# A change to a kernel

A Trainium2 kernel in Tile for eight cores. Each change is traced through the code before it is run; then its result is given, and at the end why.

## The inputs

From the reference program:

~~~python
kernel_name = 'mk_seq_postln_d1_jaxref_r8_846206'
~~~

The reference program's inputs, by name, type and shape, before any split over the cores:

~~~text
L0_attn_X: bfloat16 [2, 1024, 256]
L0_attn_ln_g: bfloat16 [256]
L0_attn_ln_b: bfloat16 [256]
L0_attn_Wq: bfloat16 [256, 256]
L0_attn_bq: bfloat16 [256]
L0_attn_Wk: bfloat16 [256, 256]
L0_attn_bk: bfloat16 [256]
L0_attn_Wv: bfloat16 [256, 256]
L0_attn_bv: bfloat16 [256]
L0_attn_Wo: bfloat16 [256, 256]
L0_attn_bo: bfloat16 [256]
L0_ffn_U: bfloat16 [8, 256, 64]
L0_ffn_V: bfloat16 [8, 64, 256]
L0_ffn_W1: bfloat16 [256, 256]
L0_ffn_b1: bfloat16 [256]
L0_ffn_W2: bfloat16 [256, 8]
L0_ffn_b2: bfloat16 [8]
~~~

## The kernel

This version passes the check below.

~~~python
import concourse.bass as bass
import concourse.tile as tile
from concourse import mybir
F32 = mybir.dt.float32
BF16 = mybir.dt.bfloat16
I32 = mybir.dt.int32
ALU = mybir.AluOpType
ACTF = mybir.ActivationFunctionType
AX = mybir.AxisListType
SHIFT = 28.0
FB_ENGINES = (mybir.EngineType.PE, mybir.EngineType.DVE, mybir.EngineType.Activation, mybir.EngineType.Pool, mybir.EngineType.SP)
NEG = -1.0e30
SUM_MIN, SUM_MAX = 1.0e-30, 1.0e30
ALL_OK = 0x47000000
def input_shard_spec():
    return {"L0_attn_X": ("core_a", None, None)}
def kernel(tc, ins, outs):
    nc = tc.nc
    X = ins["L0_attn_X"]
    out = outs[0]
    with tc.sbuf_pool(name="cst", bufs=1) as cst, tc.sbuf_pool(name="wk", bufs=2) as wk, \
            tc.sbuf_pool(name="pp", bufs=4) as pp, \
            tc.psum_pool(name="ps_s", bufs=2) as ps_s, tc.psum_pool(name="ps_m", bufs=2) as ps_m, \
            tc.psum_pool(name="ps_a", bufs=2) as ps_a, \
            tc.manual_schedule(engines={mybir.EngineType.PE, mybir.EngineType.Pool, mybir.EngineType.DVE, mybir.EngineType.Activation}):
        def T(shape, dt, name):
            return cst.tile(shape, dt, name=name)
        x2 = X[0, :, :]
        xT = [T([128, 2, 512], BF16, "xT%d" % n) for n in range(2)]
        xr = [T([128, 4, 256], BF16, "xr%d" % n) for n in range(2)]
        xo = T([128, 2, 1, 256], BF16, "xo")
        wq = T([128, 2, 256], BF16, "wq")
        wkk = T([128, 2, 256], BF16, "wkk")
        wv = T([128, 2, 256], BF16, "wv")
        wo = T([128, 2, 256], BF16, "wo")
        w1 = T([128, 2, 256], BF16, "w1")
        w2 = T([128, 2, 8], BF16, "w2")
        u_sb = T([128, 2, 8, 64], BF16, "u_sb")
        vT = T([128, 2, 512], BF16, "vT")
        g = T([128, 2], BF16, "g")
        b = T([128, 2], BF16, "b")
        bq = T([128, 2], BF16, "bq")
        bv = T([128, 2], BF16, "bv")
        b1 = T([128, 2], BF16, "b1")
        bo = T([1, 256], BF16, "bo")
        b2 = T([1, 8], BF16, "b2")
        def wap(n):
            return ins[n].rearrange("(t p) e -> p t e", p=128)
        def vap(n):
            return ins[n].rearrange("(t p) -> p t", p=128)
        def xr_load(n):
            nc.scalar.dma_start(out=xr[n][:], in_=x2[512 * n:512 * (n + 1), :].rearrange("(t p) d -> p t d", p=128))
        nc.gpsimd.dma_start(out=g[:], in_=vap("L0_attn_ln_g"))
        xr_load(0)
        nc.sync.dma_start(out=wkk[:], in_=wap("L0_attn_Wk"))
        nc.sync.dma_start_transpose(out=xT[0][:], in_=x2[0:512, :])
        nc.scalar.dma_start(out=wq[:], in_=wap("L0_attn_Wq"))
        nc.scalar.dma_start(out=wv[:], in_=wap("L0_attn_Wv"))
        nc.scalar.preload_act_table_set("natural_log_exp_and_others")
        onesb = T([128, 128], BF16, "onesb")
        ident = T([128, 128], BF16, "ident")
        cen = T([128, 2, 128], BF16, "cen")
        negt = T([128, 132], BF16, "negt")
        Lw = T([128, 132], BF16, "Lw")
        L = T([128, 128], BF16, "L")
        pidx = T([128, 1], I32, "pidx")
        m_eo = T([128, 2], F32, "m_eo")
        eps = T([128, 1], F32, "eps")
        ones48 = T([128, 48], BF16, "ones48")
        vp = T([128, 8, 8, 48], BF16, "vp")
        gf = T([128, 2], F32, "gf")
        gd = T([128, 2], BF16, "gd")
        gq = T([128, 2, 256], BF16, "gq")
        gv = T([128, 2, 256], BF16, "gv")
        nc.vector.memset(onesb[:], 1.0)
        nc.vector.memset(cen[:, 1, :], -1.0 / 256)
        nc.vector.memset(eps[:], 1e-5)
        nc.vector.memset(ones48[:], 1.0)
        nc.vector.memset(ones48[:, 16:32], 0.0)
        nc.gpsimd.iota(pidx[:], pattern=[[0, 1]], base=0, channel_multiplier=1)
        nc.gpsimd.affine_select(out=ident[:], in_=onesb[:], pattern=[[-1, 128]], compare_op=ALU.is_equal,
                                fill=0.0, base=0, channel_multiplier=1)
        nc.gpsimd.dma_start(out=b[:], in_=vap("L0_attn_ln_b"))
        nc.gpsimd.dma_start(out=bq[:], in_=vap("L0_attn_bq"))
        nc.gpsimd.tensor_scalar(out=cen[:, 0, :], in0=ident[:], scalar1=-1.0 / 256, scalar2=None, op0=ALU.add)
        nc.gpsimd.memset(negt[:], NEG)
        for r in range(4):
            nc.gpsimd.affine_select(out=Lw[32 * r:32 * r + 32, :], in_=negt[32 * r:32 * r + 32, :], pattern=[[1, 132]],
                                    compare_op=ALU.is_gt, fill=0.0, base=-3, channel_multiplier=-4)
        nc.gpsimd.memset(vp[:, 0:4, :, 16:32], 0.0)
        nc.gpsimd.dma_start(out=bv[:], in_=vap("L0_attn_bv"))
        nc.gpsimd.dma_start(out=b1[:], in_=vap("L0_ffn_b1"))
        nc.gpsimd.memset(vp[:, 4:8, :, 16:32], 0.0)
        nc.gpsimd.dma_start(out=bo[:], in_=ins["L0_attn_bo"][:].unsqueeze(0))
        nc.gpsimd.dma_start(out=w2[:], in_=wap("L0_ffn_W2"))
        nc.gpsimd.dma_start(out=b2[:], in_=ins["L0_ffn_b2"][:].unsqueeze(0))
        Mw = T([128, 516], F32, "Mw")
        nc.gpsimd.memset(Mw[:], NEG)
        nc.gpsimd.affine_select(out=Mw[:], in_=Mw[:], pattern=[[1, 516]], compare_op=ALU.is_gt, fill=0.0, base=-3, channel_multiplier=-4)
        b1f = T([128, 2], F32, "b1f")
        nc.gpsimd.tensor_copy(out=b1f[:], in_=b1[:])
        xr_load(1)
        nc.sync.dma_start_transpose(out=xT[1][:], in_=x2[512:1024, :])
        nc.sync.dma_start(out=wo[:], in_=wap("L0_attn_Wo"))
        pid_sp = nc.sync.partition_id()
        c_sp = pid_sp % 4
        nc.sync.dma_start(
            out=xo[:],
            in_=x2.rearrange("(h p c) d -> p h c d", h=2, c=4)[:, :, bass.ds(c_sp, 1), :],
        )
        for t in range(2):
            nc.sync.dma_start(out=u_sb[:, t, :, :], in_=ins["L0_ffn_U"].rearrange("k (t p) r -> t p k r", p=128)[t])
        nc.sync.dma_start(out=w1[:], in_=wap("L0_ffn_W1"))
        nc.sync.dma_start_transpose(out=vT[:], in_=ins["L0_ffn_V"].rearrange("k r d -> (k r) d"))
        st = T([128, 8, 6], F32, "st")
        mv = T([128, 8, 2], F32, "mv")
        rk = T([128, 8], F32, "rk")
        rhi = T([128, 8], BF16, "rhi")
        rlo = T([128, 8], BF16, "rlo")
        lnv = T([128, 8], F32, "lnv")
        def stats_dve(ts):
            for t in ts:
                nc.vector.bn_stats(out=st[:, t, :], in_=xr[t // 4][:, t % 4, :])
            for t in ts:
                nc.vector.bn_aggr(out=mv[:, t, :], in_=st[:, t, :])
        def stats_act(n):
            s = slice(4 * n, 4 * n + 4)
            nc.scalar.activation(out=lnv[:, s], in_=mv[:, s, 1], func=ACTF.Ln, bias=eps[:, 0:1])
            nc.scalar.activation(out=rk[:, s], in_=lnv[:, s], func=ACTF.Exp, scale=-0.5)
        def split(n):
            s = slice(4 * n, 4 * n + 4)
            nc.vector.tensor_copy(out=rhi[:, s], in_=rk[:, s])
            nc.vector.tensor_tensor(out=rlo[:, s], in0=rk[:, s], in1=rhi[:, s], op=ALU.subtract)
        def stile():
            return ps_s.tile([128, 2, 512], F32, name="s")
        def mtile(shape, dt=F32):
            return ps_m.tile(shape, dt, name="m")
        def atile():
            return ps_a.tile([128, 512], F32, name="acc")
        ck = T([128, 2, 256], BF16, "ck")
        cq = T([128, 2, 256], BF16, "cq")
        cv = T([128, 2, 256], BF16, "cv")
        kT = T([128, 2, 1024], BF16, "kT")
        qm = T([128, 2, 2, 256], BF16, "qm")
        cqv = T([128, 2], F32, "cqv")
        pbv = T([128, 2], F32, "pbv")
        cvb = T([128, 2], BF16, "cvb")
        def rB(n, p):
            for i in range(2):
                for t in range(4):
                    nc.tensor.matmul(p[:, 128 * t:128 * (t + 1)],
                                     lhsT=(rhi, rlo)[i][:, 4 * n + t:4 * n + t + 1].broadcast_to([128, 128]), rhs=ident[:],
                                     start=i == 0 and t == 0, stop=i == 1, skip_group_check=True)
        def kmm(n, T_, dst):
            for kt in range(2):
                nc.tensor.matmul(dst, lhsT=ck[:, kt, 128 * T_:128 * (T_ + 1)], rhs=xT[n][:, kt, :], start=kt == 0, stop=kt == 1)
        def qmm(h, T_, dst):
            for kt in range(2):
                nc.tensor.matmul(dst, lhsT=cq[:, kt, 128 * T_:128 * (T_ + 1)],
                                 rhs=xT[h][:, kt, :].rearrange("p (i c) -> p c i", c=4)[:, bass.ds(c_pe, 1), :],
                                 start=kt == 0, stop=kt == 1)
        def vmm(t, dst):
            for kt in range(2):
                nc.tensor.matmul(dst, lhsT=xT[t // 4][:, kt, 128 * (t % 4):128 * (t % 4 + 1)], rhs=cv[:, kt, :],
                                 start=kt == 0, stop=kt == 1)
        def vevac(t, src, eng):
            dst = vp[:, t, :, :].rearrange("p a (e x) -> p a e x", x=16)[:, :, 0:3:2, :]
            src = src.rearrange("p (a e d) -> p a e d", e=2, d=16)
            if eng is nc.scalar:
                nc.scalar.mul(out=dst, in_=src, mul=rk[:, t:t + 1])
            else:
                eng.tensor_scalar(out=dst, in0=src, scalar1=rk[:, t:t + 1], scalar2=None, op0=ALU.mult)
        def qevac(h, q, rbs):
            qt = wk.tile([128, 2, 128], F32, name="qt")
            qb = wk.tile([128, 2, 128], BF16, name="qb")
            rown = rbs.rearrange("p (i c) -> p c i", c=4)[:, bass.ds(c_dve, 1), :]
            nc.vector.tensor_tensor(out=qt[:], in0=q, in1=rown.broadcast_to([128, 2, 128]), op=ALU.mult)
            nc.vector.tensor_scalar(out=qb[:, 0, :], in0=qt[:, 0, :], scalar1=cqv[:, 0:1], scalar2=None, op0=ALU.add)
            if True:
                nc.vector.tensor_scalar(out=qb[:, 1, :], in0=qt[:, 1, :], scalar1=cqv[:, 1:2], scalar2=None, op0=ALU.add)
            for e in range(2):
                nc.vector.tensor_scalar(out=qm[:, :, e, 128 * h:128 * (h + 1)], in0=qb[:], scalar1=m_eo[:, e:e + 1],
                                        scalar2=None, op0=ALU.mult)
        def dummy(dst, n, width=512):
            for _ in range(n):
                nc.tensor.matmul(dst[:, 0:width], lhsT=onesb[:], rhs=onesb[:, 0:1].broadcast_to([128, width]), start=True, stop=True)
        if True:
            sA, sB = stile(), stile()
            dummy(sA[:, 1, :], 10)
            pid_pe = nc.tensor.partition_id()
            c_pe = pid_pe % 4
            pid_dve = nc.vector.partition_id()
            c_dve = pid_dve % 4
            nc.vector.tensor_scalar(out=pidx[:], in0=pidx[:], scalar1=16, scalar2=None, op0=ALU.bitwise_and)
            nc.vector.tensor_scalar(out=m_eo[:, 0:1], in0=pidx[:], scalar1=0.0, scalar2=None, op0=ALU.is_equal)
            nc.vector.tensor_scalar(out=m_eo[:, 1:2], in0=pidx[:], scalar1=0.0, scalar2=None, op0=ALU.is_gt)
            nc.vector.tensor_copy(out=gf[:], in_=g[:])
            nc.vector.tensor_scalar(out=gd[:], in0=g[:], scalar1=1.0 / 256, scalar2=None, op0=ALU.mult)
            pc_k = atile()
            for kt in range(2):
                nc.tensor.matmul(pc_k[:, 0:256], lhsT=gd[:, kt:kt + 1].broadcast_to([128, 128]), rhs=wkk[:, kt, :],
                                 start=kt == 0, stop=kt == 1)
            dummy(sA[:, 1, :], 3)
            stats_dve(range(4))
            stats_act(0)
            def gam(dst, src):
                for t in range(2):
                    nc.vector.tensor_scalar(out=dst[:, t, :], in0=src[:, t, :], scalar1=gf[:, t:t + 1], scalar2=None, op0=ALU.mult)
            def center(dst, src, ps):
                pc = ps.rearrange("p (m e) -> p m e", m=2)
                for mt in range(2):
                    for kt in range(2):
                        nc.tensor.matmul(pc[:, mt, :], lhsT=cen[:, 0 if mt == kt else 1, :], rhs=src[:, kt, :],
                                         start=kt == 0, stop=kt == 1)
                nc.scalar.copy(out=dst[:], in_=pc)
            gam(gq, wq)
            for t in range(2):
                nc.vector.scalar_tensor_tensor(out=ck[:, t, :], in0=wkk[:, t, :], scalar=gf[:, t:t + 1], in1=pc_k[:, 0:256],
                                               op0=ALU.mult, op1=ALU.subtract)
            center(cq, gq, sA[:, 0, :])
            split(0)
            gam(gv, wv)
            kmm(0, 0, sB[:, 0, :])
            rb0, rbs0 = atile(), T([128, 512], F32, "rbs0")
            rB(0, rb0)
            nc.scalar.copy(out=rbs0[:], in_=rb0[:])
            pcv = mtile([128, 512])
            center(cv, gv, pcv[:])
            pb = mtile([128, 4])
            for i, w in enumerate((wq, wv)):
                for T_ in range(2):
                    for kt in range(2):
                        nc.tensor.matmul(pb[:, 2 * i + T_:2 * i + T_ + 1], lhsT=w[:, kt, 128 * T_:128 * (T_ + 1)], rhs=b[:, kt:kt + 1],
                                         start=kt == 0, stop=kt == 1)
            pq0 = atile()
            pq0v = pq0[:, 0:256].rearrange("p (t i) -> p t i", t=2)
            for T_ in range(2):
                qmm(0, T_, pq0v[:, T_:T_ + 1, :])
            nc.vector.tensor_copy(out=L[:].unsqueeze(1), in_=Lw[:, bass.ds(3 - c_dve, 128)].unsqueeze(1))
            nc.vector.tensor_tensor(out=cqv[:], in0=pb[:, 0:2], in1=bq[:], op=ALU.add)
            nc.vector.tensor_copy(out=pbv[:], in_=pb[:, 2:4])
            nc.vector.tensor_tensor(out=kT[:, 0, 0:512], in0=sB[:, 0, :], in1=rbs0[:], op=ALU.mult)
            qevac(0, pq0v, rbs0[:])
            pv = [mtile([128, 2, 256]), None]
            for j in range(2):
                vmm(j, pv[0][:, j, :])
            kt1 = mtile([128, 512])
            kmm(0, 1, kt1[:])
            pv[1] = atile()[:].rearrange("p (a b) -> p a b", a=2)
            for j in range(2):
                vmm(2 + j, pv[1][:, j, :])
            for t in range(2):
                vevac(t, pv[0][:, t, :], nc.scalar)
            for t in range(2):
                vevac(2 + t, pv[1][:, t, :], nc.vector)
            nc.vector.tensor_tensor(out=kT[:, 1, 0:512], in0=kt1[:], in1=rbs0[:], op=ALU.mult)
            stats_dve(range(4, 8))
        uT = T([128, 4, 256], BF16, "uT")
        rbs1 = T([128, 512], F32, "rbs1")
        pq1 = []
        def f_qmm1():
            pq1.append(mtile([128, 2, 128]))
            for T_ in range(2):
                qmm(1, T_, pq1[0][:, T_:T_ + 1, :])
        def f_rb1():
            split(1)
            nc.vector.tensor_tensor(out=cvb[:], in0=pbv[:], in1=bv[:], op=ALU.add)
            p = mtile([128, 512])
            rB(1, p)
            nc.vector.tensor_copy(out=rbs1[:], in_=p[:])
            qevac(1, pq1[0][:], rbs1[:])
        def f_k1(T_):
            def f():
                pk = mtile([128, 512])
                kmm(1, T_, pk[:])
                nc.vector.tensor_tensor(out=kT[:, T_, 512:1024], in0=pk[:], in1=rbs1[:], op=ALU.mult)
            return f
        def f_v1(tt):
            def f():
                pv = mtile([128, 2, 256])
                for j in range(2):
                    vmm(2 * tt + j, pv[:, j, :])
                for j in range(2):
                    vevac(2 * tt + j, pv[:, j, :], nc.vector)
            return f
        def f_u(jj):
            def f():
                pu = mtile([128, 2, 256], BF16)
                for j in range(2):
                    for dt in range(2):
                        nc.tensor.transpose(pu[:, j, 128 * dt:128 * (dt + 1)],
                                            u_sb[:, dt, 4 * jj + 2 * j:4 * jj + 2 * j + 2, :].rearrange("p k r -> p (k r)"), ident[:])
                nc.vector.tensor_copy(out=uT[:, 2 * jj:2 * jj + 2, :], in_=pu[:])
            return f
        yo = [T([128, 256], BF16, "y0"), T([128, 256], BF16, "y1")]
        avs = [T([128, 2, 128], BF16, "av%d" % h) for h in range(2)]
        recs = [T([128, 2, 128], F32, "rec%d" % h) for h in range(2)]
        pairs = []
        order = [(0, T_, e, 0) for T_ in range(2) for e in range(2)]
        order += [(1, T_, e, c) for c in range(2) for T_ in range(2) for e in range(2)]
        for h, T_, e, c in order:
            segs, off = [], 0
            for t in range(4 * c, 4 * c + 4):
                c0 = 32 * (t - 4 * h) if t // 4 == h else 0
                segs.append((t, c0, 128 - c0, off))
                off += 128 - c0
            pairs.append((h, T_, e, segs, off, e == 0 and c == 0, e == 1 and c == h))
        S_t, P_t, acc_t = {}, {}, {}
        def emit_S(k, rp):
            h, T_, e, segs, width, first, last = pairs[k]
            if rp == 0:
                P_t[k] = pp.tile([128, 4, 512], BF16, name="P")
            S = stile()
            if k > 0 and rp == 0:
                dummy(S[:, 0, :], 1, 256 if width == 512 else 160)
                if k in (3, 4):
                    dummy(S[:, 0, :], 2)
            for (t, c0, w, off) in segs:
                diag = t // 4 == h
                for rr in range(2):
                    r = 2 * rp + rr
                    nc.tensor.matmul(S[:, rr, off:off + w], lhsT=kT[32 * r:32 * r + 32, T_, 128 * t:128 * (t + 1)],
                                     rhs=qm[32 * r:32 * r + 32, T_, e, 128 * h + c0:128 * h + c0 + w],
                                     start=True, stop=not diag, skip_group_check=True)
                if diag:
                    for rr in range(2):
                        r = 2 * rp + rr
                        nc.tensor.matmul(S[:, rr, off:off + 32], lhsT=L[32 * r:32 * r + 32, :],
                                         rhs=ident[32 * r:32 * r + 32, 32 * r:32 * r + 32], start=False, stop=True,
                                         skip_group_check=True)
            nc.scalar.activation(out=P_t[k][:, 2 * rp:2 * rp + 2, 0:width], in_=S[:, :, 0:width], func=ACTF.Exp,
                                 scale=0.25, bias=-SHIFT)
        def emit_PV(k):
            h, T_, e, segs, width, first, last = pairs[k]
            if first:
                acc_t[h, T_] = atile()
            acc = acc_t[h, T_]
            P = P_t[k]
            for (t, c0, w, off) in segs:
                for o in range(2):
                    for r in range(4):
                        lhsT = vp[:, t, 4 * T_ + r, 16 * e:16 * e + 32] if o == 0 else ones48[:, 16 * e:16 * e + 32]
                        nc.tensor.matmul(acc[32 * r:32 * r + 32, 128 * o + c0:128 * o + c0 + w], lhsT=lhsT, rhs=P[:, r, off:off + w],
                                         start=first and t == 0 and o == 0, stop=True, skip_group_check=True,
                                         tile_position=(0, 32 * r))
        def fin(h, T_):
            def f():
                acc = acc_t[h, T_]
                nc.vector.reciprocal(out=recs[h][:, T_, :], in_=acc[:, 128:256])
                nc.vector.tensor_tensor(out=avs[h][:, T_, :], in0=acc[:, 0:128], in1=recs[h][:, T_, :], op=ALU.mult)
            return f
        def ln(src, dst, nm, bias):
            s6 = wk.tile([128, 6], F32, name=nm + "s")
            m2 = wk.tile([128, 2], F32, name=nm + "m")
            l = wk.tile([128, 1], F32, name=nm + "l")
            r = wk.tile([128, 1], F32, name=nm + "r")
            nc.vector.bn_stats(out=s6[:], in_=src)
            nc.vector.bn_aggr(out=m2[:], in_=s6[:])
            nc.scalar.activation(out=l[:], in_=m2[:, 1:2], func=ACTF.Ln, bias=bias)
            nc.scalar.activation(out=r[:], in_=l[:], func=ACTF.Exp, scale=-0.5)
            nc.vector.tensor_scalar(out=dst, in0=src, scalar1=m2[:, 0:1], scalar2=r[:, 0:1],
                                    op0=ALU.subtract, op1=ALU.mult)
        shares = {}
        def tail(h, share=None):
            def pm(big=False):
                if h == 1 and big:
                    return stile()[:, 0, :]
                return mtile([128, 512])[:]
            po = pm(True)[:, 0:256]
            x1 = wk.tile([128, 256], BF16, name="x1")
            x1T = wk.tile([128, 2, 128], BF16, name="x1T")
            hT = wk.tile([128, 2, 128], BF16, name="hT")
            nm = wk.tile([128, 1], F32, name="nm")
            ex = wk.tile([128, 8], BF16, name="ex")
            es = wk.tile([128, 1], F32, name="es")
            vxs = wk.tile([128, 512], F32, name="vxs")
            if share is None:
                share = (wk.tile([128, 1], F32, name="ee"), wk.tile([128, 256], BF16, name="x1e"),
                         wk.tile([128, 4, 128], BF16, name="vx"))
            ee, x1e, vx = share
            shares[h] = share
            def s0():
                nc.tensor.matmul(po, lhsT=ident[:], rhs=xo[:, h, 0, :], start=True, stop=False)
                for T_ in range(2):
                    nc.tensor.matmul(po, lhsT=cvb[:, T_:T_ + 1].broadcast_to([128, 128]), rhs=wo[:, T_, :], start=False, stop=False)
                nc.tensor.matmul(po, lhsT=onesb[0:1, :], rhs=bo[:], start=False, stop=False)
            def s1():
                for T_ in range(2):
                    nc.tensor.matmul(po, lhsT=avs[h][:, T_, :], rhs=wo[:, T_, :], start=False, stop=T_ == 1)
                ln(po, x1[:], "l1", eps[:, 0:1])
            def s2():
                pt = mtile([128, 2, 128], BF16)
                for dt in range(2):
                    nc.tensor.transpose(pt[:, dt, :], x1[:, 128 * dt:128 * (dt + 1)], ident[:])
                nc.vector.tensor_copy(out=x1T[:], in_=pt[:])
            def s3():
                ph = [pm(True)[:, 0:128], pm()[:, 0:128]]
                for mt in range(2):
                    for kt in range(2):
                        nc.tensor.matmul(ph[mt], lhsT=w1[:, kt, 128 * mt:128 * (mt + 1)], rhs=x1T[:, kt, :],
                                         start=kt == 0, stop=kt == 1)
                    if h == 1 and mt == 1:
                        nc.scalar.activation(out=hT[:, mt, :], in_=ph[mt], func=ACTF.Relu, bias=b1f[:, mt:mt + 1])
                    else:
                        nc.vector.tensor_scalar(out=hT[:, mt, :], in0=ph[mt], scalar1=b1f[:, mt:mt + 1], scalar2=0.0,
                                                op0=ALU.add, op1=ALU.max)
            def s4():
                pl = mtile([128, 8])
                nc.tensor.matmul(pl[:], lhsT=onesb[0:1, :], rhs=b2[:], start=True, stop=False)
                for mt in range(2):
                    nc.tensor.matmul(pl[:], lhsT=hT[:, mt, :], rhs=w2[:, mt, :], start=False, stop=mt == 1)
                pvx = pm(True)
                for j in range(4):
                    for kt in range(2):
                        nc.tensor.matmul(pvx[:, 128 * j:128 * (j + 1)], lhsT=vT[:, kt, 128 * j:128 * (j + 1)], rhs=x1T[:, kt, :],
                                         start=kt == 0, stop=kt == 1)
                nc.vector.tensor_reduce(out=nm[:], in_=pl[:], axis=AX.X, op=ALU.max, negate=True)
                nc.scalar.activation(out=ex[:], in_=pl[:], func=ACTF.Exp, bias=nm[:])
                if h == 0:
                    nc.vector.tensor_copy(out=vxs[:], in_=pvx)
                else:
                    nc.scalar.copy(out=vxs[:], in_=pvx)
                nc.vector.tensor_reduce(out=es[:], in_=ex[:], axis=AX.X, op=ALU.add)
                nc.vector.tensor_scalar(out=x1e[:], in0=x1[:], scalar1=es[:], scalar2=None, op0=ALU.mult)
                nc.vector.scalar_tensor_tensor(out=ee[:], in0=es[:], scalar=1e-5, in1=es[:], op0=ALU.mult, op1=ALU.mult)
            peb = []
            def s5():
                p = mtile([128, 512])
                peb.append(p)
                for k in range(8):
                    nc.tensor.matmul(p[64 * (k % 2):64 * (k % 2) + 64, 128 * (k // 2):128 * (k // 2 + 1)],
                                     lhsT=ex[:, k:k + 1].broadcast_to([128, 64]),
                                     rhs=ident[:], start=True, stop=True, skip_group_check=True)
                for jj in range(2):
                    nc.vector.tensor_tensor(out=vx[:, 2 * jj:2 * jj + 2, :].rearrange("p a b -> p (a b)"),
                                            in0=p[:, 256 * jj:256 * (jj + 1)], in1=vxs[:, 256 * jj:256 * (jj + 1)], op=ALU.mult)
            def s6():
                pf = pm(True)[:, 0:256]
                nc.tensor.matmul(pf, lhsT=ident[:], rhs=x1e[:], start=True, stop=False)
                for j in range(4):
                    nc.tensor.matmul(pf, lhsT=vx[:, j, :], rhs=uT[:, j, :], start=False, stop=j == 3)
                ln(pf, yo[h][:], "l2", ee[:, 0:1])
            return [s0, s1, s2, s3, s4, s5, s6]
        ok = [T([128, 2, 128], BF16, "ok%d" % h) for h in range(2)]
        okn = [T([1, 1], F32, "okn%d" % h) for h in range(2)]
        flag = {}
        def guard(h, T_):
            def f():
                a = wk.tile([128, 128], F32, name="ga")
                c = wk.tile([128, 128], F32, name="gc")
                rec = recs[h][:, T_, :]
                nc.gpsimd.tensor_scalar(out=a[:], in0=rec, scalar1=1.0 / SUM_MAX, scalar2=None, op0=ALU.is_ge)
                nc.gpsimd.tensor_scalar(out=c[:], in0=rec, scalar1=1.0 / SUM_MIN, scalar2=None, op0=ALU.is_le)
                nc.gpsimd.tensor_tensor(out=ok[h][:, T_, :], in0=a[:], in1=c[:], op=ALU.mult)
            return f
        def guard_sum(h):
            def f():
                p = mtile([1, 256])
                nc.tensor.matmul(p[:], lhsT=onesb[:, 0:1], rhs=ok[h][:].rearrange("p a b -> p (a b)"), start=True, stop=True)
                nc.vector.tensor_reduce(out=okn[h][:], in_=p[:], axis=AX.X, op=ALU.add)
                flag[h] = nc.values_load(okn[h][:].bitcast(I32), engines=FB_ENGINES, min_val=0, max_val=ALL_OK,
                                         skip_runtime_bounds_check_because="the count of a 0/1 tile lies in its bounds")
            return f
        xnm, xsm, xP, xPT = T([128, 1], F32, "xnm"), T([128, 1], F32, "xsm"), T([128, 2, 512], BF16, "xP"), T([128, 4, 128], BF16, "xPT")
        xq, xV = T([128, 4, 128], BF16, "xq"), T([128, 8, 176], BF16, "xV")
        xS, mk = T([128, 2, 512], F32, "xS"), T([128, 512], F32, "mk")
        qflat = qm[:].rearrange("p t e i -> p (t e) i")
        vflat = vp[:].rearrange("p t a x -> p t (a x)")
        def exact(h):
            n = 512 * (h + 1)
            xSf, xPf = xS[:].rearrange("p a b -> p (a b)")[:, 0:n], xP[:].rearrange("p a b -> p (a b)")[:, 0:n]
            nc.vector.tensor_copy(out=mk[:].unsqueeze(1), in_=Mw[:, bass.ds(3 - c_dve, 512)].unsqueeze(1))
            nc.vector.memset(avs[h][:], 0.0)
            nc.vector.memset(xq[:], 0.0)
            with tc.For_i(0, 4, 1) as i:
                T_ = i // 2
                acc = atile()
                for r in range(4):
                    R = slice(32 * r, 32 * r + 32)
                    nc.vector.tensor_copy(out=xq[R, r:r + 1, :], in_=qflat[R, bass.ds(i, 1), 128 * h:128 * h + 128])
                nc.vector.tensor_copy(out=xV[:, 0:4 * h + 4, :], in_=vflat[:, 0:4 * h + 4, bass.ds(192 * T_ + 16 * (i % 2), 176)])
                for r in range(4):
                    R = slice(32 * r, 32 * r + 32)
                    for c in range(h + 1):
                        S = mtile([128, 512])
                        nc.tensor.matmul(S[:].unsqueeze(1), lhsT=xq[:, r, :], rhs=kT[:, bass.ds(T_, 1), 512 * c:512 * c + 512],
                                         start=True, stop=True)
                        if c == h:
                            nc.vector.tensor_tensor(out=xS[:, c, :], in0=S[:], in1=mk[:], op=ALU.add)
                        else:
                            nc.vector.tensor_copy(out=xS[:, c, :], in_=S[:])
                    nc.vector.tensor_reduce(out=xnm[:], in_=xSf, axis=AX.X, op=ALU.max, negate=True)
                    nc.vector.tensor_scalar(out=xnm[:], in0=xnm[:], scalar1=0.25, scalar2=None, op0=ALU.mult)
                    nc.scalar.activation(out=xPf, in_=xSf, func=ACTF.Exp, scale=0.25, bias=xnm[:])
                    nc.vector.tensor_reduce(out=xsm[:], in_=xPf, axis=AX.X, op=ALU.add)
                    nc.vector.reciprocal(out=xsm[:], in_=xsm[:])
                    nc.vector.tensor_scalar(out=xPf, in0=xPf, scalar1=xsm[:], scalar2=None, op0=ALU.mult)
                    for c in range(h + 1):
                        pt = mtile([128, 4, 128], BF16)
                        for j in range(4):
                            nc.tensor.transpose(pt[:, j, :], xP[:, c, 128 * j:128 * (j + 1)], ident[:])
                        nc.vector.tensor_copy(out=xPT[:], in_=pt[:])
                        for j in range(4):
                            nc.tensor.matmul(acc[R, 0:128], lhsT=xV[:, 4 * c + j, 48 * r:48 * r + 32],
                                             rhs=xPT[:, j, :], start=c == 0 and j == 0, stop=c == h and j == 3,
                                             skip_group_check=True, tile_position=(0, 32 * r))
                av = avs[h][:, bass.ds(T_, 1), :]
                nc.vector.tensor_tensor(out=av, in0=acc[:, 0:128].unsqueeze(1), in1=av, op=ALU.add)
        tails = {}
        def start_tail(h, n):
            def f():
                tails[h] = tail(h)
                for i in range(n):
                    tails[h][i]()
            return f
        def st_(h, i):
            return lambda: tails[h][i]()
        def f_dummy(n, width=512):
            def f():
                d = mtile([128, 512])
                dummy(d, n, width)
            return f
        def fallback(h, n):
            with tc.If(flag[h] < ALL_OK, preferred_fallthrough_block=False):
                exact(h)
                ts = tail(h, shares[h])
                for i in range(n):
                    ts[i]()
        pre = {1: [lambda: stats_act(1)]}
        fill = {0: [f_qmm1], 1: [f_rb1], 3: [fin(0, 0), fin(0, 1), guard(0, 0), guard(0, 1), f_k1(0)],
                4: [start_tail(0, 2), f_k1(1)], 5: [f_v1(2), st_(0, 2)], 6: [f_u(0), st_(0, 3), f_v1(3)],
                7: [f_u(1), st_(0, 4)], 8: [st_(0, 5)], 9: [fin(1, 0), guard(1, 0), st_(0, 6), guard_sum(0)],
                11: [fin(1, 1), guard(1, 1)]}
        N = len(pairs)
        emit_S(0, 0)
        emit_S(0, 1)
        for k in range(N):
            for f in pre.get(k, []):
                f()
            if k + 1 < N:
                emit_S(k + 1, 0)
                emit_S(k + 1, 1)
            else:
                fallback(0, 7)
                start_tail(1, 1)()
            emit_PV(k)
            for f in fill.get(k, []):
                f()
        tails[1][1]()
        tails[1][2]()
        tails[1][3]()
        guard_sum(1)()
        tails[1][4]()
        tails[1][5]()
        fallback(1, 6)
        tails[1][6]()
        ev = [T([128, 8, 256], BF16, "ev0"), T([128, 8, 256], BF16, "ev1")]
        with tc.collective(replica_groups=[list(range(8))], shared_outs=[ev[0][:], ev[1][:]], sems=2) as cc:
            for h in range(2):
                inc = cc.remote_dma_broadcast_einops(ev[h][:], yo[h][:], remote_sem=cc.sems[h], repeat="R p f -> S p R f")
                cc.wait_inc(cc.sems[h], inc, acquire=[ev[h][:]])
        for h in range(2):
            dst = out.rearrange("b (h p c) d -> h p b (c d)", h=2, p=128, c=4)[h]
            (nc.sync if h == 0 else nc.scalar).dma_start(out=dst, in_=ev[h][:].rearrange("p (b c) d -> p b (c d)", b=2))
~~~

## The check

Each version is built for the chip and then run in the instruction-level simulator with its race detector on. The run must end, and the outputs must be finite and agree with the reference within bounds. A version can fail by a data race, a semaphore race, a deadlock, NaN or inf, wrong values, a read of memory that it has not written, or a refusal by the build. The simulator fills memory that was never written with NaN and refuses most reads of bytes that still belong to an earlier tile. Tile gives a tile its slot at its first write; tiles of one tag take their slots in the order in which the code first writes them, while other ready work may be reordered; a deadlock over slots is found when the kernel is built.

## Change 1, to the kernel above

~~~diff
--- before.py
+++ after.py
@@ -269,6 +269,13 @@
             rB(1, p)
             nc.vector.tensor_copy(out=rbs1[:], in_=p[:])
             qevac(1, pq1[0][:], rbs1[:])
+        xob = T([128, 2, 256], BF16, "xob")
+        def f_cbo():
+            p = mtile([128, 512])
+            for T_ in range(2):
+                nc.tensor.matmul(p[:, 0:256], lhsT=cvb[:, T_:T_ + 1].broadcast_to([128, 128]), rhs=wo[:, T_, :], start=T_ == 0, stop=False)
+            nc.tensor.matmul(p[:, 0:256], lhsT=onesb[0:1, :], rhs=bo[:], start=False, stop=True)
+            nc.vector.tensor_tensor(out=xob[:], in0=xo[:, :, 0, :], in1=p[:, 0:256].unsqueeze(1).broadcast_to([128, 2, 256]), op=ALU.add)
         def f_k1(T_):
             def f():
                 pk = mtile([128, 512])
@@ -306,15 +313,15 @@
                 off += 128 - c0
             pairs.append((h, T_, e, segs, off, e == 0 and c == 0, e == 1 and c == h))
         S_t, P_t, acc_t = {}, {}, {}
+        DUM = {1: (160, 1), 2: (160, 1), 3: (256, 1), 4: (512, 2)}
         def emit_S(k, rp):
             h, T_, e, segs, width, first, last = pairs[k]
             if rp == 0:
                 P_t[k] = pp.tile([128, 4, 512], BF16, name="P")
             S = stile()
             if k > 0 and rp == 0:
-                dummy(S[:, 0, :], 1, 256 if width == 512 else 160)
-                if k in (3, 4):
-                    dummy(S[:, 0, :], 2)
+                w, n = DUM.get(k, (0, 0))
+                dummy(S[:, 0, :], n, w)
             for (t, c0, w, off) in segs:
                 diag = t // 4 == h
                 for rr in range(2):
@@ -349,21 +356,22 @@
                 nc.vector.reciprocal(out=recs[h][:, T_, :], in_=acc[:, 128:256])
                 nc.vector.tensor_tensor(out=avs[h][:, T_, :], in0=acc[:, 0:128], in1=recs[h][:, T_, :], op=ALU.mult)
             return f
-        def ln(src, dst, nm, bias):
+        def ln_tiles(nm):
+            return wk.tile([128, 2], F32, name=nm + "m"), wk.tile([128, 1], F32, name=nm + "r")
+        def ln_a(src, mr, nm, bias):
             s6 = wk.tile([128, 6], F32, name=nm + "s")
-            m2 = wk.tile([128, 2], F32, name=nm + "m")
             l = wk.tile([128, 1], F32, name=nm + "l")
-            r = wk.tile([128, 1], F32, name=nm + "r")
             nc.vector.bn_stats(out=s6[:], in_=src)
-            nc.vector.bn_aggr(out=m2[:], in_=s6[:])
-            nc.scalar.activation(out=l[:], in_=m2[:, 1:2], func=ACTF.Ln, bias=bias)
-            nc.scalar.activation(out=r[:], in_=l[:], func=ACTF.Exp, scale=-0.5)
-            nc.vector.tensor_scalar(out=dst, in0=src, scalar1=m2[:, 0:1], scalar2=r[:, 0:1],
+            nc.vector.bn_aggr(out=mr[0][:], in_=s6[:])
+            nc.scalar.activation(out=l[:], in_=mr[0][:, 1:2], func=ACTF.Ln, bias=bias)
+            nc.scalar.activation(out=mr[1][:], in_=l[:], func=ACTF.Exp, scale=-0.5)
+        def ln_b(src, mr, dst):
+            nc.vector.tensor_scalar(out=dst, in0=src, scalar1=mr[0][:, 0:1], scalar2=mr[1][:, 0:1],
                                     op0=ALU.subtract, op1=ALU.mult)
         shares = {}
-        def tail(h, share=None):
+        def tail(h, redo=False, share=None):
             def pm(big=False):
-                if h == 1 and big:
+                if h == 1 and big and not redo:
                     return stile()[:, 0, :]
                 return mtile([128, 512])[:]
             po = pm(True)[:, 0:256]
@@ -374,20 +382,19 @@
             ex = wk.tile([128, 8], BF16, name="ex")
             es = wk.tile([128, 1], F32, name="es")
             vxs = wk.tile([128, 512], F32, name="vxs")
-            if share is None:
-                share = (wk.tile([128, 1], F32, name="ee"), wk.tile([128, 256], BF16, name="x1e"),
-                         wk.tile([128, 4, 128], BF16, name="vx"))
-            ee, x1e, vx = share
-            shares[h] = share
+            ee = wk.tile([128, 1], F32, name="ee")
+            x1e = wk.tile([128, 256], BF16, name="x1e")
+            vx = wk.tile([128, 4, 128], BF16, name="vx")
+            mr1 = ln_tiles("l1")
+            mr2 = share[1] if share else ln_tiles("l2")
             def s0():
-                nc.tensor.matmul(po, lhsT=ident[:], rhs=xo[:, h, 0, :], start=True, stop=False)
-                for T_ in range(2):
-                    nc.tensor.matmul(po, lhsT=cvb[:, T_:T_ + 1].broadcast_to([128, 128]), rhs=wo[:, T_, :], start=False, stop=False)
-                nc.tensor.matmul(po, lhsT=onesb[0:1, :], rhs=bo[:], start=False, stop=False)
+                nc.tensor.matmul(po, lhsT=ident[:], rhs=xob[:, h, :], start=True, stop=False)
             def s1():
                 for T_ in range(2):
                     nc.tensor.matmul(po, lhsT=avs[h][:, T_, :], rhs=wo[:, T_, :], start=False, stop=T_ == 1)
-                ln(po, x1[:], "l1", eps[:, 0:1])
+                ln_a(po, mr1, "l1", eps[:, 0:1])
+            def s1b():
+                ln_b(po, mr1, x1[:])
             def s2():
                 pt = mtile([128, 2, 128], BF16)
                 for dt in range(2):
@@ -435,12 +442,16 @@
                     nc.vector.tensor_tensor(out=vx[:, 2 * jj:2 * jj + 2, :].rearrange("p a b -> p (a b)"),
                                             in0=p[:, 256 * jj:256 * (jj + 1)], in1=vxs[:, 256 * jj:256 * (jj + 1)], op=ALU.mult)
             def s6():
-                pf = pm(True)[:, 0:256]
+                pf = share[0] if share else pm(True)[:, 0:256]
+                if not redo or h == 0:
+                    shares[h] = (pf, mr2)
                 nc.tensor.matmul(pf, lhsT=ident[:], rhs=x1e[:], start=True, stop=False)
                 for j in range(4):
                     nc.tensor.matmul(pf, lhsT=vx[:, j, :], rhs=uT[:, j, :], start=False, stop=j == 3)
-                ln(pf, yo[h][:], "l2", ee[:, 0:1])
-            return [s0, s1, s2, s3, s4, s5, s6]
+                ln_a(pf, mr2, "l2", ee[:, 0:1])
+            def s7():
+                ln_b(shares[h][0], mr2, yo[h][:])
+            return [s0, s1, s1b, s2, s3, s4, s5, s6, s7]
         ok = [T([128, 2, 128], BF16, "ok%d" % h) for h in range(2)]
         okn = [T([1, 1], F32, "okn%d" % h) for h in range(2)]
         flag = {}
@@ -458,6 +469,9 @@
                 p = mtile([1, 256])
                 nc.tensor.matmul(p[:], lhsT=onesb[:, 0:1], rhs=ok[h][:].rearrange("p a b -> p (a b)"), start=True, stop=True)
                 nc.vector.tensor_reduce(out=okn[h][:], in_=p[:], axis=AX.X, op=ALU.add)
+            return f
+        def load_flag(h):
+            def f():
                 flag[h] = nc.values_load(okn[h][:].bitcast(I32), engines=FB_ENGINES, min_val=0, max_val=ALL_OK,
                                          skip_runtime_bounds_check_because="the count of a 0/1 tile lies in its bounds")
             return f
@@ -521,39 +535,44 @@
                 dummy(d, n, width)
             return f
         def fallback(h, n):
+            load_flag(h)()
             with tc.If(flag[h] < ALL_OK, preferred_fallthrough_block=False):
                 exact(h)
-                ts = tail(h, shares[h])
+                ts = tail(h, True, shares[1] if h else None)
                 for i in range(n):
                     ts[i]()
-        pre = {1: [lambda: stats_act(1)]}
-        fill = {0: [f_qmm1], 1: [f_rb1], 3: [fin(0, 0), fin(0, 1), guard(0, 0), guard(0, 1), f_k1(0)],
-                4: [start_tail(0, 2), f_k1(1)], 5: [f_v1(2), st_(0, 2)], 6: [f_u(0), st_(0, 3), f_v1(3)],
-                7: [f_u(1), st_(0, 4)], 8: [st_(0, 5)], 9: [fin(1, 0), guard(1, 0), st_(0, 6), guard_sum(0)],
-                11: [fin(1, 1), guard(1, 1)]}
+        pos = {(0, "a"): [f_qmm1], (1, "m"): [lambda: stats_act(1)], (1, "c"): [f_rb1], (2, "c"): [fin(0, 0), guard(0, 0)],
+               (3, "a"): [f_k1(0)], (3, "c"): [fin(0, 1), guard(0, 1)], (4, "a"): [f_cbo],
+               (5, "a"): [start_tail(0, 3)], (5, "c"): [f_v1(2), guard_sum(0)], (6, "a"): [f_v1(3)], (6, "c"): [st_(0, 3)],
+               (7, "a"): [st_(0, 4)], (7, "c"): [f_u(0), f_u(1)], (8, "a"): [st_(0, 5)], (8, "c"): [f_k1(1)],
+               (9, "c"): [fin(1, 0), guard(1, 0), st_(0, 6)], (10, "c"): [st_(0, 7)],
+               (11, "a"): [start_tail(1, 1)], (11, "c"): [fin(1, 1), guard(1, 1), st_(0, 8)]}
         N = len(pairs)
+        def at(k, x):
+            for f in pos.get((k, x), []):
+                f()
         emit_S(0, 0)
         emit_S(0, 1)
         for k in range(N):
-            for f in pre.get(k, []):
-                f()
+            at(k, "m")
             if k + 1 < N:
                 emit_S(k + 1, 0)
+            at(k, "a")
+            if k + 1 < N:
                 emit_S(k + 1, 1)
-            else:
-                fallback(0, 7)
-                start_tail(1, 1)()
             emit_PV(k)
-            for f in fill.get(k, []):
-                f()
+            at(k, "c")
         tails[1][1]()
+        fallback(0, 9)
         tails[1][2]()
         tails[1][3]()
+        tails[1][4]()
         guard_sum(1)()
-        tails[1][4]()
         tails[1][5]()
-        fallback(1, 6)
         tails[1][6]()
+        tails[1][7]()
+        fallback(1, 8)
+        tails[1][8]()
         ev = [T([128, 8, 256], BF16, "ev0"), T([128, 8, 256], BF16, "ev1")]
         with tc.collective(replica_groups=[list(range(8))], shared_outs=[ev[0][:], ev[1][:]], sems=2) as cc:
             for h in range(2):
~~~

### Trace

1. Hunks in order.
 - `f_cbo`: one "m" PSUM tile, new SBUF tile `xob` (1 KiB per partition).
 - `DUM`: warm-up matmuls in `S[:, 0, :]` only for k=1..4.
 - `ln` split into `ln_a`/`ln_b`, with `ln_tiles` (tags l1m, l1r, l2m, l2r in `wk`, bufs 2).
 - `tail(h, redo, share)`: `pm` uses "m" on a redo; `ee`, `x1e`, `vx` are no longer shared.
 - `s0` reads `xob`; new stages `s1b`, `s7`; `s6` records `shares[h] = (pf, mr2)`.
 - `guard_sum` loses `values_load`, which moves to `load_flag`, called from `fallback`.
 - `pre`/`fill` become `pos` with slots m, a, c; the end of the program is reordered.

2. `f_cbo` operands. It runs at (4,"a"). `cvb` is written in `f_rb1` at (1,"c"); `wo`, `bo`, `xo` are DMA loads issued before the loop. The group is start at T_=0, then T_=1, then the `bo` matmul with `stop=True`, all on columns 0:256 of one bank. The DVE add has one PSUM input (fp32, broadcast by a zero step) and one SBUF input `xo[:, :, 0, :]`, shape [128,2,256], to bf16 SBUF. The Trainium skill's PSUM page allows at most one PSUM tensor input for a VectorE instruction, and this has exactly one. First read of `xob` is `s0` at (5,"a"), later in the program.

3. Is the value the same? Before, `po` summed xo, cvb·wo, bo and av·wo in fp32. Now xo + cvb·wo + bo is rounded once to bf16 before an identity matmul. That adds about 2^-9 relative error to a sum that is normalised and stored as bf16 `x1` anyway. Small beside the existing roundings; the bound itself is not printed.

4. `DUM`. For k=5..11 `(0, 0)` gives `range(0)`, no matmul. `w` is rebound by the `for (t, c0, w, off)` loop. k=1..3 have width 128+96+64+32 = 320; k=4 has 512. Every column read by Exp is still written by its own `start=True` matmul, so the dummies carried no data.

5. Data order under `pos`, k by k.
 - k=0: `f_qmm1` in "a"; `pq1` is read in `f_rb1` at (1,"c"), after `stats_act(1)` at (1,"m").
 - `qm` columns 128:256 are written at (1,"c"); pair 4, the first with h=1, has its S emitted at k=3.
 - `fin(0,0)` at (2,"c") follows PV(0) and PV(1); `fin(0,1)` at (3,"c") follows PV(2) and PV(3).
 - `kT[:, 0, 512:]` is written at (3,"a") and first read by pair 8, emitted at k=7. `kT[:, 1, 512:]` is written at (8,"c"); pair 10 is the first reader, emitted at k=9.
 - `vp` t=4..7 is written at (5,"c") and (6,"a"); PV(8) is the first reader.
 - `uT` at (7,"c"), read by `s6` at (10,"c").
 - `fin(1,0)` at (9,"c") after PV(9); `fin(1,1)` at (11,"c") after PV(11).
 Each producer precedes its consumer.

6. Stage indices. The list is now s0, s1, s1b, s2, s3, s4, s5, s6, s7 = 0..8. `start_tail(0, 3)` runs 0..2, then 3 at k=6, 4 at 7, 5 at 8, 6 at 9, 7 at 10, 8 at 11. Tail 1 runs 0 at (11,"a"), then 1, 2, 3, 4, 5, 6, 7, 8 after the loop. `fallback(0, 9)` runs 0..8 and `fallback(1, 8)` runs 0..7. None skipped.

7. "m" slots (2). Could three be live in program order?
 - k=1: `pq1` and `rB`'s p: two, both end in `f_rb1`.
 - (5,"a"): `po` lives through `s1b` in the same call; then `pv` and `guard_sum`, one each.
 - (7,"a"): two `ph`; (8,"a"): `pl` and `pvx`; (9,"c"): `p`.
 - (10,"c"): `pf` stays live until `s7` at (11,"c"). Between them lies `s0` of tail 1, which uses "s", and PV(11), which uses `acc`.
 Maximum two, so no slot cycle here.

8. "s" slots (2) and "acc" (2). Tail 1's `po` is first written at (11,"a"), after both S tiles of pair 11 have been emitted with their Exp. It stays live across `fallback(0)` until `s1b`. Inside that block redo stages with h=0 and `exact` take only "m" and "acc". `acc(1,1)` is finished by `fin(1,1)` before the block, so `exact`'s `atile()` has a free slot. In `fallback(1)`, `pf` of tail 1 holds one "s" slot; the redo has `redo` true, so its `po`, `ph`, `pvx` are "m", at most two at once. `acc(1,0)` was freed at (9,"c") as well.

9. `wk` slots. l1m of tail 1 is written in `tails[1][1]`, then the redo of tail 0 writes a third l1m inside the If while tail 1's is live. Tail 0's own l1m was last read in `s1b` at (5,"a"), so a slot is free. Other tags of tail 1 (x1, ex, vx) were created earlier than the redo's but are first written after it; slots go by first write, so creation order does not matter. For l2m: tail 0, redo 0, tail 1, each finished before the next but one. The tags existed before, so space grows only by `xob`.

10. Does the output survive both branches? Fallback 0: `s7` of tail 0 has written `yo[0]`; in the If the redo sets `shares[0]` to its own `pf` (condition `not redo or h == 0`) and `s7` rewrites `yo[0]`. Fallback 1: `shares[1]` is set in `tails[1][7]`, before `fallback(1, 8)` reads it. The redo writes the same `pf` and the same `mr2` (`share[1]`) and leaves `shares[1]` alone. Then `tails[1][8]` runs `ln_b(shares[1][0], mr2, yo[1][:])`, which reads values defined whether or not the block ran. Redo `ee`, `x1e`, `vx` are written and read wholly inside the block.

11. `po` group of tail 1: `s0` opens it at (11,"a"), PV(11) writes an `acc` bank, then `s1` closes it. Could anything clear its has_written bits? On the PSUM page `first_mm` clears only its own bank and quadrants; PV is in another bank, and two live tiles never share one. The group stays intact and is read by `bn_stats` and, later, `ln_b`.

12. Flags. `guard_sum(0)` at (5,"c") reads `ok[0]`, both halves written by Pool at (2,"c") and (3,"c"). `okn[0]` and `okn[1]` are separate tiles, each written once. `load_flag(h)()` sits right before the `If` that uses `flag[h]`. A full count is 256·128 = 32768, whose float pattern is 0x47000000. For h=1, `guard_sum(1)` follows `guard(1,1)` and precedes `fallback(1)`. Closed.

13. Remaining names: no call to the removed `ln` is left (`s1`, `s6` use `ln_a`). `tail(h)` from `start_tail` matches the new signature. The collective still reads `yo` after `tails[1][8]`.

14. Weighing. No ordering, slot or naming fault emerges. The riskiest new access is `s7` of tail 1 reading `pf` and `mr2` after a conditional rewrite; `pf = share[0] if share else ...` together with `mr2 = share[1] if share` closes it. Residual doubt lies in the extra bf16 rounding of `xob` and in tiles held across the If. The forecast is a pass.

Verdict before the run: it passes the check (chance of passing: 87 in 100).

### Result

The version passed the check.

## Why change 1 passed

A near version deadlocked:

~~~text
concourse.bass_interp.DeadlockException: Deadlock detected!
Tile m_1351 (needed by I-1333, BassTileLoopBlock from kernel.py::489) is waiting for a slot of tag 'm' (without tag= or offset=, a tile's tag is its name) of pool 'ps_m' (bufs=2); only 1 of that tag's slots is held (by m_1246), but this control-flow block can't start until as many are free as its body uses.
If the tiles on a line above must be live at the same time, raise bufs= for their tag or give some of them another tag.
Core 0, ins I-1441, InstMatmult from kernel.py::392 deadlocked waiting for instruction I-1333, BassTileLoopBlock from kernel.py::489 to start in instruction I-1441
[cut]
~~~

From that version to this one:

~~~diff
--- before.py
+++ after.py
@@ -370,6 +370,5 @@
                                     op0=ALU.subtract, op1=ALU.mult)
         shares = {}
-        def tail(h, share=None):
-            redo = share is not None
+        def tail(h, redo=False, share=None):
             def pm(big=False):
                 if h == 1 and big and not redo:
@@ -388,5 +387,5 @@
             vx = wk.tile([128, 4, 128], BF16, name="vx")
             mr1 = ln_tiles("l1")
-            mr2 = share[1] if redo else ln_tiles("l2")
+            mr2 = share[1] if share else ln_tiles("l2")
             def s0():
                 nc.tensor.matmul(po, lhsT=ident[:], rhs=xob[:, h, :], start=True, stop=False)
@@ -444,6 +443,7 @@
                                             in0=p[:, 256 * jj:256 * (jj + 1)], in1=vxs[:, 256 * jj:256 * (jj + 1)], op=ALU.mult)
             def s6():
-                pf = share[0] if redo else pm(True)[:, 0:256]
-                shares[h] = (pf, mr2)
+                pf = share[0] if share else pm(True)[:, 0:256]
+                if not redo or h == 0:
+                    shares[h] = (pf, mr2)
                 nc.tensor.matmul(pf, lhsT=ident[:], rhs=x1e[:], start=True, stop=False)
                 for j in range(4):
@@ -539,5 +539,5 @@
             with tc.If(flag[h] < ALL_OK, preferred_fallthrough_block=False):
                 exact(h)
-                ts = tail(h, shares[h])
+                ts = tail(h, True, shares[1] if h else None)
                 for i in range(n):
                     ts[i]()
~~~

The easiest place to break is `fallback(0, 9)`, whose `exact` holds a `For_i` loop using both "m" slots, for `S` and `pt`, while `ps_m` has `bufs=2`. The message gives the rule here: this control-flow block can't start until as many slots of tag 'm' are free as its body uses. So no "m" tile may stay live across that loop.

In the near version the h=0 redo received `shares[0]`, and `pf = share[0] if redo else pm(True)[:, 0:256]` made its `s6` write tail 0's own `pf` again. For h=0 `pm` takes `mtile`, so that tile, likely `m_1246`, stayed held past the loop that had to start first. The message shows one slot held, the loop waiting, and I-1441 waiting for the loop; by the printed hunk offsets I-1441 is the `ident`/`xob` matmul of `s0`, likely the redo's.

Here `tail(h, True, shares[1] if h else None)` gives the h=0 redo no share. It allocates a fresh `pf` after the loop, `shares[0]` is replaced, and tail 0's `pf` ends at `s7` at (11,"c"). For h=1 the shared `pf` comes from `stile()`, a tag from which `exact` and the redo take no tile of their own; the redo only writes that `pf` again. The kernel before the change shared only `wk` tiles, no PSUM tile.

On a chip. No chip run of this version is shown, and a pass in the simulator leaves that open.

The trace in hindsight. The forecast was right. Steps 7, 8 and 10 together hold the deciding facts: `pf` of tail 0 ends at `s7` at (11,"c"), the h=0 redo takes its own `pf`, and the only PSUM tile that tail 1 holds across the first If is of tag "s". They were not joined into the real risk. Step 8 asked whether `exact` finds a free "acc" slot, but never whether both "m" slots are free when the loop starts, and step 14 ranked tail 1's `pf` as the riskiest access. The pass settles step 3's doubt about `xob` rounding for the tested inputs, and that the slots held across the If let the kernel build. It does not show that the fallback arms were executed.

To carry over. When a change keeps a PSUM tile live across a conditional block that contains a loop, count the slots of each tag the loop body uses against those still held when it starts; a tile that is used again after the loop counts as held.
